# A change to a kernel

A Trainium2 kernel in raw Bass. Each change is traced through the code before it is run; then its result is given, and at the end why.

## The inputs

From the reference program:

~~~python
kernel_name = 'mk_adj_preln_d1_adj_r2_001c57'
_drawn_inputs = setup_inputs
def setup_inputs(seed: int=0):
    np.random.seed(seed)
    _w = jnp.asarray
    def _rec_inputs():
        import jax
        import jax.numpy as jnp
        _gk = jax.random.key(seed)
        x = 7.22e-05 + 1 * jax.random.normal(jax.random.fold_in(_gk, 1), (32, 256, 1024), jnp.float32)
        _a = jax.random.bernoulli(jax.random.fold_in(_gk, 2), 0.03125, (256, 256))
        _a = jnp.logical_or(_a, jnp.swapaxes(_a, -1, -2))
        _a = jnp.logical_or(_a, jnp.eye(256, dtype=bool))
        _af = _a.astype(jnp.float32)
        _af = _af * jax.random.uniform(jax.random.fold_in(_gk, 3), (256, 256), jnp.float32, 0.05, 0.0885215)
        adj = _af
        return (x, adj)
    x, adj = _rec_inputs()
    def _L0_gnn_setup():
        import jax, jax.numpy as jnp
        import numpy as np
        B, S, N = (8, 256, 1024)
        HID = 256
        K = 8
        def _construct_adj(x, k):
            Bn, Sn, Nn = x.shape
            fv = x.mean(axis=1)
            nf = fv / jnp.linalg.norm(fv, axis=1, keepdims=True)
            sim = nf[:, :, None] * nf[:, None, :]
            kk = min(k, Nn - 1)
            _, idx = jax.lax.top_k(sim, kk + 1)
            idx = idx[..., 1:]
            b_ix = jnp.arange(Bn)[:, None, None]
            r_ix = jnp.arange(Nn)[None, :, None]
            adj = jnp.zeros((Bn, Nn, Nn), x.dtype).at[b_ix, r_ix, idx].set(1.0)
            adj = jnp.maximum(adj, jnp.swapaxes(adj, 1, 2))
            d = jnp.arange(Nn)
            adj = adj.at[:, d, d].set(1.0)
            return adj
        def _gc(x, adj, W, b):
            deg = adj.sum(axis=2, keepdims=True)
            deg = jnp.where(deg == 0, jnp.ones_like(deg), deg)
            h = x @ W.T + b
            return jnp.einsum('bij,bjh->bih', adj / deg, h)
        key = jax.random.key(seed)
        k0, k1, k2 = jax.random.split(key, 3)
        x = jax.random.normal(k0, (B, S, N), jnp.float32)
        W1 = jax.random.normal(k1, (HID, S), jnp.float32) * 0.02
        b1 = jnp.zeros((HID,), jnp.float32)
        W2 = jax.random.normal(k2, (S, HID), jnp.float32) * 0.02
        b2 = jnp.zeros((S,), jnp.float32)
        return {'x': x, 'W1': W1, 'b1': b1, 'W2': W2, 'b2': b2}
    _L0_gnn_all = _L0_gnn_setup()
    _L0_gnn_in = {k: v for k, v in _L0_gnn_all.items() if k in ('b1', 'b2')}
    del _L0_gnn_all
    return {'x': x, 'adj': adj, 'L0_gnn_b1': _L0_gnn_in['b1'], 'L0_gnn_b2': _L0_gnn_in['b2']}
def setup_inputs(seed=0):
    import zlib
    import numpy as np
    out = dict(_drawn_inputs(seed))
    spreads = {'L0_gnn_b1': (0.0, 0.341), 'L0_gnn_b2': (0.0, 0.1)}
    factors = {}
    for name, (base, spread) in spreads.items():
        noise = np.random.default_rng([zlib.crc32(name.encode()), seed]).standard_normal(out[name].shape)
        drawn = base * np.exp(spread * noise) if base else spread * noise
        out[name] = jnp.asarray(drawn.astype(out[name].dtype))
    for name, factor in factors.items():
        out[name] = (out[name] * factor).astype(out[name].dtype)
    return out
~~~

## The kernel

This version passes the check below. Parts that the changes do not touch are left out, as marked.

~~~python
from contextlib import ExitStack
import numpy as np
import concourse.bass as bass
from concourse import mybir
F32 = mybir.dt.float32
F32R = mybir.dt.float32r
BF16 = mybir.dt.bfloat16
ALU = mybir.AluOpType
ACT = mybir.ActivationFunctionType
AX_X = mybir.AxisListType.X
P = 128
KF = 2
N = 1024
H = 512
G = 4
RING = 8
LEAD = 6
K_TOP = 8
NCLS = 8
T_MARK = -1e-30
M_MARK = -4.0
PAST = -5.0
BIG = -(2.0 ** 120)
C_COMMON, C_STATIC = 4, 6
D0 = float(K_TOP + 1)
def class_tables():
    bits = [(c & 1, 1 - (c >> 2), (c >> 1) & 1) for c in range(NCLS)]
    pick = np.array([[(1 - zc) * ms + zc * es for _, ms, es in bits] for zc, _, _ in bits], np.float32)
    adj = np.maximum(pick, pick.T)
    own = 1.0 - np.diag(adj)
    return adj, own
COLS = {}
def constants():
    adj, own = class_tables()
# ... lines 35 to 42 stand in the diff
        ("own", np.tile(own[None], (P, 1))),
        ("adj_common", np.tile(adj[None, :, C_COMMON] * D0, (P, 1))),
        ("adj_static", np.tile(adj[None, :, C_STATIC], (P, 1))),
# ... lines 46 to 52 stand in the diff
        COLS[name] = (at, at + a.shape[1])
        at += a.shape[1]
    small = np.concatenate([a for _, a in parts], 1).astype(np.float32)
    mask = np.zeros((P, G, P), np.float32)
    spread = np.zeros((P, G + 1, P), np.float32)
    for j in range(G):
        for c in range(NCLS):
            if c not in (C_COMMON, C_STATIC):
# ... lines 61 to 67 stand in the diff
    LOOPS = NB // RING - 1
    S_WID, T_WID = small.shape[1], staged.shape[1]
    with ExitStack() as ctx:
        def sb(name, shape, dt=F32):
            return ctx.enter_context(nc.sbuf_tensor(name, shape, dt))
        def pb(name, shape, dt=F32):
            return ctx.enter_context(nc.psum_tensor(name, shape, dt))
        def sem(name):
            return ctx.enter_context(nc.semaphore(name))
        xb = sb("xb", [P, RING, KF, N])
        hb = sb("hb", [P, RING, KF, N])
        h_hi = sb("h_hi", [P, KF, N], F32R)
        h_lo = sb("h_lo", [P, KF, N], F32R)
        r = sb("r", [P, KF, N])
# ... lines 82 to 97 stand in the diff
        stats = sb("stats", [P, KF, 2, 6])
        mv = sb("mv", [P, KF, 2])
        std = sb("std", [P, KF])
        rstd = sb("rstd", [P, 2, KF])
        nmean = sb("nmean", [P, 2, KF])
        h_tot = sb("h_tot", [P, RING, KF])
        h_top = sb("h_top", [P, 2, KF])
        h_sta = sb("h_sta", [P, 2, KF])
        best = sb("best", [G, 8])
        first = sb("first", [G, 8])
        cnt = sb("cnt", [P, 1])
        cnt_d = sb("cnt_d", [P, G * NCLS])
        cnt_b = sb("cnt_b", [P, G, NCLS])
        mix = sb("mix", [P, 2, G, NCLS, NCLS])
        deg = sb("deg", [P, G, NCLS])
        rdeg = sb("rdeg", [P, 2, G, NCLS])
        rdeg2 = sb("rdeg2", [P, 2, G])
        src1 = sb("src1", [P, KF, NCLS])
        pre = sb("pre", [P, KF, NCLS])
        src2 = sb("src2", [P, 2, KF, NCLS])
        beta = sb("beta", [P, 2, KF, 2])
# ... lines 119 to 132 stand in the diff
        x_loaded = [sem(f"x_loaded{i}") for i in range(RING)]
        x_stored = [sem(f"x_stored{i}") for i in range(RING)]
        consts_loaded = sem("consts_loaded")
        zeroed = sem("zeroed")
        consts_ready = sem("consts_ready")
        stats_ready = sem("stats_ready")
        std_ready = sem("std_ready")
# ... lines 140 to 154 stand in the diff
        sums_ready = sem("sums_ready")
        src1_ready = sem("src1_ready")
        x1_done = sem("x1_done")
        beta_ready = sem("beta_ready")
        hhi_ready = sem("hhi_ready")
        hlo_ready = sem("hlo_ready")
# ... lines 161 to 167 stand in the diff
        l2_done = sem("l2_done")
        out_ready = sem("out_ready")
        dve_stats = sem("dve_stats")
        dve_rstd = sem("dve_rstd")
        dve_top = sem("dve_top")
        dve_pre = sem("dve_pre")
# ... lines 174 to 179 stand in the diff
        dve_init = sem("dve_init")
        block = ctx.enter_context(nc.Block())
        def slots(eng, slot):
            if LOOPS > 1:
                with eng.Fori(0, LOOPS, 1) as it:
                    for j in range(RING):
# ... lines 186 to 192 left out
        def at(it, j, per, k):
            return it * (RING * per) + (per * j + k)
        def at_group(it, j, per, k):
            return it * (RING // G * per) + (per * (j // G) + k)
        @block.sync
        def _(sp):
            sp.dma_start(xb[:, 0], x[0].rearrange("(k p) n -> p k n", p=P)).then_inc(x_loaded[0], 16)
            sp.dma_start(cst[:], small).then_inc(consts_loaded, 16)
            sp.dma_start(r[:].rearrange("p k n -> p (k n)")[:, 0:T_WID], staged).then_inc(consts_loaded, 16)
# ... lines 202 to 204 left out
            for b in range(1, RING):
                sp.dma_start(xb[:, b], x[b].rearrange("(k p) n -> p k n", p=P)).then_inc(x_loaded[b], 16)
            x_all = x.rearrange("b (k p) n -> p b k n", p=P)
            out_all = out.rearrange("b (k p) n -> p b k n", p=P)
            def slot(it, j, last):
                b = it * RING + j
                sp.wait_ge(out_ready, at(it, j, 4, 8))
# ... lines 212 to 214 left out
                if not last:
                    sp.wait_ge(x_stored[j], it * 16 + 16)
                    nb = it * RING + (j + RING)
                    nxt = x_all[:, nb:nb + 1] if isinstance(nb, int) else x_all[:, bass.ds(nb, 1)]
                    sp.dma_start(xb[:, j:j + 1], nxt).then_inc(x_loaded[j], 16)
            slots(sp, slot)
            for j in range(RING):
# ... lines 222 to 238 stand in the diff
                nc.scalar.activation(h_hi[:, :, n], hb[:, a, :, n], ACT.Copy).then_inc(hhi_ready, 1)
            def relu(it, j, half, m):
                u = 2 * half + m
                par = j % 2
                act.wait_ge(l1_done, at(it, j, 4, u + 1))
                if u == 0:
                    act.wait_ge(beta_ready, at(it, j, 1, 1))
                com = dict(bias=beta[:, par, m, 0:1], scale=1.0 / (D0 * D0))
                if half == 0:
                    nc.scalar.activation(r[:, m, K_TOP + 1:H], ps[u][:, K_TOP + 1:H], ACT.Relu,
                                         accum_out=acc[:, m, 0:1], **com)
                    nc.scalar.activation(r[:, m, 0:1], ps[u][:, 0:1], ACT.Relu,
                                         accum_out=acc[:, m, 1:2], **com)
                    last = nc.scalar.activation(
                        r[:, m, 1:K_TOP + 1], ps[u][:, 1:K_TOP + 1], ACT.Relu, bias=beta[:, par, m, 1:2],
                        scale=rdeg2[:, (j // G) % 2, j % G:j % G + 1],
                        accum_out=src2[:, par, m, C_STATIC:C_STATIC + 1])
                else:
# ... lines 257 to 285 stand in the diff
        @block.gpsimd
        def _(pool):
# ... lines 288 to 296 stand in the diff
                pool.wait_ge(hhi_ready, at(it, j, 2, 2 * k + half + 1))
                nc.gpsimd.tensor_tensor(h_lo[:, :, n], hb[:, a, :, n], h_hi[:, :, n].bitcast(F32),
                                        ALU.subtract).then_inc(hlo_ready, 1)
            def sources(it, j, k):
                t = j + k
                a, par, gp, g = t % RING, t % 2, (t // G) % 2, t % G
                rd = rdeg[:, gp, g]
                pool.wait_ge(sums_ready, at(it, j, 1, k + 1))
                if t % G == 0:
                    pool.wait_ge(deg_ready, at_group(it, t, 1, 1))
                for c, sums in ((slice(0, 4), h_tot[:, a]), (slice(4, 8, 2), h_top[:, par]),
                                (slice(5, 8, 2), h_sta[:, par])):
                    n = len(range(*c.indices(NCLS)))
                    last = nc.gpsimd.tensor_tensor(
                        src1[:, :, c], rd[:, c].unsqueeze(1).broadcast_to([P, KF, n]),
                        sums.unsqueeze(2).broadcast_to([P, KF, n]), ALU.mult)
                last.then_inc(src1_ready, 1)
            def tables(it, j, k):
# ... lines 315 to 325 stand in the diff
                                      c_("adj_common").unsqueeze(1).broadcast_to([P, G, NCLS]))
                nc.gpsimd.tensor_tensor(
                    mx[:, :, :, C_STATIC], c_("adj_static").unsqueeze(1).broadcast_to([P, G, NCLS]),
                    deg[:, :, C_STATIC].unsqueeze(2).broadcast_to([P, G, NCLS]),
                    ALU.mult).then_inc(pool_group, 1)
                pool.wait_ge(pool_group, at_group(it, t, 2, 1))
                nc.gpsimd.tensor_tensor(
                    mx, mx, c_("keep_own").rearrange("p (c s) -> p c s", c=NCLS).unsqueeze(1).broadcast_to(shape),
                    ALU.add).then_inc(pool_group, 1)
                pool.wait_ge(pool_group, at_group(it, t, 2, 2))
                nc.gpsimd.tensor_tensor(
                    mx, mx, rdeg[:, gp].unsqueeze(3).broadcast_to(shape), ALU.mult).then_inc(mix_ready, 1)
            pool.wait_ge(consts_ready, 1)
            for a in range(LEAD):
                sum_chunks(0, 0, a)
# ... lines 341 to 373 stand in the diff
                pe.wait_ge(code_ready, at_group(it, t, 1, 1))
                for half in range(2):
# ... lines 376 to 381 stand in the diff
                t = j + k
                if t % G == 0:
                    pe.wait_ge(cnt_copied, at_group(it, t, 1, 1))
                for half in range(2):
                    n = slice(half * H, half * H + H)
                    last = nc.tensor.matmul(ps_c[:, n], spread[:, t % G], code[:, n], start=True, stop=True)
                last.then_inc(cls_done, 1)
            def class_values(it, j, k):
                pe.wait_ge(src1_ready, at(it, j, 1, k + 1))
                pe.wait_ge(sums_ready, at(it, j, 1, k + 1))
                for m in range(KF):
                    for kf in range(KF):
# ... lines 394 to 456 stand in the diff
            def hold(s, value):
                dve.wait_ge(s, value)
                nc.vector.memset(cell[:], 0.0)
            def moments(it, j, k):
                a = (j + k) % RING
                q = (j + k) // RING
                dve.wait_ge(x_loaded[a], it * 16 + 16 * (q + 1))
                for kf in range(KF):
                    for half in range(2):
                        last = nc.vector.bn_stats(stats[:, kf, half], xb[:, a, kf, half * H:half * H + H])
                last.then_inc(dve_stats, 1)
                hold(dve_stats, at(it, j, 1, k + 1))
                for kf in range(KF):
                    last = nc.vector.bn_aggr(mv[:, kf], stats[:, kf].rearrange("p a b -> p (a b)"))
                last.then_inc(stats_ready, 1)
            def scales(it, j, k):
                a = (j + k) % RING
                dve.wait_ge(std_ready, at(it, j, 1, k + 1))
                nc.vector.reciprocal(rstd[:, a % 2], std[:]).then_inc(dve_rstd, 1)
                dve.wait_ge(dve_rstd, at(it, j, 1, k + 1))
                nc.vector.scalar_tensor_tensor(nmean[:, a % 2], mv[:, :, 0], -1.0, rstd[:, a % 2],
                                               ALU.mult, ALU.mult).then_inc(norm_ready, 1)
            def node_sums(it, j, k):
                t = j + k
                a, par = t % RING, t % 2
                dve.wait_ge(h_ready, at(it, j, 1, k + 1))
                nc.vector.tensor_reduce(h_sta[:, par], hb[:, a, :, 1:K_TOP + 1], AX_X, ALU.add)
                dve.wait_ge(cls_done, at(it, j, 1, k + 1))
# ... lines 485 to 491 stand in the diff
                t = j + k
                par, gp, g = t % 2, (t // G) % 2, t % G
                dve.wait_ge(x1_done, at(it, j, 1, k + 1))
                nc.vector.tensor_tensor(pre[:], X1, bias1[:].unsqueeze(2).broadcast_to([P, KF, NCLS]),
                                        ALU.add).then_inc(dve_pre, 1)
                dve.wait_ge(dve_pre, at(it, j, 1, k + 1))
                nc.vector.tensor_scalar(src2[:, par], pre[:], 0.0, None, ALU.max)
                nc.vector.tensor_tensor(
                    beta[:, par], pre[:, :, C_COMMON:NCLS:2],
                    rdeg[:, gp, g, C_COMMON:NCLS:2].unsqueeze(1).broadcast_to([P, KF, 2]),
                    ALU.mult).then_inc(beta_ready, 1)
            def split_r(it, j, half):
# ... lines 504 to 510 stand in the diff
                nc.vector.tensor_reduce(src2[:, par, :, C_COMMON], acc[:], AX_X, ALU.add).then_inc(dve_acc, 1)
                if g == 0:
                    dve.wait_ge(mix_ready, at_group(it, j, 1, 1))
                dve.wait_ge(dve_acc, at(it, j, 1, 1))
                for kf in range(KF):
                    last = nc.vector.tensor_tensor(
                        prod[:, kf], src2[:, par, kf].unsqueeze(1).broadcast_to([P, NCLS, NCLS]),
# ... lines 518 to 531 stand in the diff
                    half, m = divmod(u, 2)
                    n = slice(half * H, half * H + H)
# ... lines 534 to 563 stand in the diff
                nc.vector.tensor_scalar(onehot[:, gp], ps_c[:], c_("cls"), None, ALU.is_equal, ALU.add,
# ... lines 565 to 596 stand in the diff
            node_sums(0, 0, 0)
            class_biases(0, 0, 0)
# ... lines 599 to 620 stand in the diff
    from concourse.bass_utils import run_bass_kernel_spmd
    small, staged = constants()
    arrays = {
        "x": np.ascontiguousarray(x),
        "w_t": np.ascontiguousarray(np.asarray(adj).T),
        "b1": np.ascontiguousarray(np.asarray(L0_gnn_b1).reshape(KF, P).T),
# ... lines 627 to 631 left out
    ins = [nc.dram_tensor(name, a.shape, F32, kind="ExternalInput").ap() for name, a in arrays.items()]
# ... lines 633 to 636 left out
~~~

## The check

Each version is built for the chip and then run in the instruction-level simulator with its race detector on. The run must end, and the outputs must be finite and agree with the reference within bounds. A version can fail by a data race, a semaphore race, a deadlock, NaN or inf, wrong values, a read of memory that it has not written, or a refusal by the build. The simulator fills memory that was never written with NaN and refuses most reads of bytes that still belong to an earlier tile. The race detector takes semaphore waits and drains, with what follows from them, as order. Queue order serves between TensorE's matmuls and transposes, except in the row-tile case below; on another engine it does not order a compute instruction's write after an earlier compute instruction's read, whatever the distance. It also counts as data races, when nothing orders them, two engines on one PSUM bank and 32-partition quadrant, reads included; two matmuls from different row tiles of one tiling mode into one bank and quadrant; and two Pool instructions in which different Q7 cores both read or both write the same 16 partitions, the cores being counted from each operand's start partition. A wait on an engine's compute instruction covers its earlier compute instructions. Most reads of SBUF or PSUM bytes last written under another tensor's name are refused, padding included.

## Change 1, to the kernel above

~~~diff
--- before.py
+++ after.py
@@ -35,8 +35,9 @@
     keep_own = np.diag(np.where(np.isin(np.arange(NCLS), (C_COMMON, C_STATIC)), 0.0, own))
     row = np.arange(P) % 32
     parts = [
-        ("cls", np.where(row < 16, row % 8, -1.0)[:, None]),
-        ("lo", np.where((row >= 8) & (row < 16), -1.0, 0.0)[:, None]),
+        ("cls", np.where(row < 24, row % 8, -1.0)[:, None]),
+        ("less_hi", np.where((row >= 8) & (row < 24), -1.0, 0.0)[:, None]),
+        ("less_mid", np.where((row >= 16) & (row < 24), -1.0, 0.0)[:, None]),
         ("eps", np.full((P, 1), 1e-5)),
         ("adj", np.tile(adj.reshape(1, -1), (P, 1))),
         ("keep_own", np.tile(keep_own.reshape(1, -1), (P, 1))),
@@ -46,7 +47,6 @@
         ("pick_n", np.array([[float(p % 32 < NCLS and (p // 32) * NCLS + p % 32 == q) for q in range(G * NCLS)]
                              for p in range(P)])),
         ("ones", np.ones((P, P))),
-        ("col", np.tile((np.arange(2 * P - 1) == P - 1)[None], (P, 1))),
     ]
     at = 0
     for name, a in parts:
@@ -61,7 +61,8 @@
                 mask[32 * j + c, j] = BIG
         spread[j, j] = 1.0
         spread[j, G, 32 * j:32 * j + 32] = 1.0
-    staged = np.concatenate([mask.reshape(P, -1), spread.reshape(P, -1)], 1)
+    col = np.tile((np.arange(P + G - 1) == G - 1)[None], (P, 1)).astype(np.float32)
+    staged = np.concatenate([mask.reshape(P, -1), spread.reshape(P, -1), col], 1)
     return small, staged
 def build(nc, x, w_t, b1, b2, small, staged, out):
     NB = x.shape[0]
@@ -82,16 +83,18 @@
         r_hi = sb("r_hi", [P, KF, N], F32R)
         r_lo = sb("r_lo", [P, KF, N], F32R)
         hsum = sb("hsum", [P, N])
+        hsum_hi = sb("hsum_hi", [P, N], F32R)
+        hsum_lo = sb("hsum_lo", [P, N], F32R)
+        col = sb("col", [P, P + G - 1], F32R)
         fv = sb("fv", [G, N + 8])
         code = sb("code", [P, N], BF16)
-        onehot = sb("onehot", [P, 2, N], F32R)
-        junk = sb("junk", [P, N], BF16)
+        onehot = sb("onehot", [P, 2, N], BF16)
         cell = sb("cell", [1, 1])
         w = sb("w", [P, KF, KF * P])
         w_hi = sb("w_hi", [P, KF, KF * P], F32R)
         w_lo = sb("w_lo", [P, KF, KF * P], F32R)
         cst = sb("cst", [P, S_WID])
-        mask = sb("mask", [P, G, P], F32R)
+        mask = sb("mask", [P, G, P], BF16)
         spread = sb("spread", [P, G + 1, P], BF16)
         bias1 = sb("bias1", [P, KF])
         bias2 = sb("bias2", [P, KF])
@@ -119,14 +122,17 @@
         acc = sb("acc", [P, KF, 3])
         prod = sb("prod", [P, KF, NCLS, NCLS])
         src3 = sb("src3", [P, KF, 96 + P])
-        v_hi = sb("v_hi", [P, KF * P], F32R)
-        tab = sb("tab", [P, KF * P], F32R)
+        v_hi = sb("v_hi", [P, KF * P], BF16)
+        v_rest = sb("v_rest", [P, KF * P])
+        v_mid = sb("v_mid", [P, KF * P], BF16)
+        tab = sb("tab", [P, KF * P], BF16)
         ps = [pb(f"ps{u}", [P, H]) for u in range(4)]
         ps_fv = pb("ps_fv", [P, N])
         ps_c = pb("ps_c", [P, N])
         V2 = ps_c[:, 0:KF * P]
         X1 = ps_c[:, KF * P:KF * P + KF * NCLS].rearrange("p (m c) -> p m c", m=KF)
         NBC = ps_c[:, H - G * NCLS:H]
+        junk = r_hi[:, :, H:N]
         def c_(name):
             a, b = COLS[name]
             return cst[:, a:b]
@@ -140,15 +146,17 @@
         norm_ready = sem("norm_ready")
         h_ready = sem("h_ready")
         hsum_ready = sem("hsum_ready")
+        hshi_ready = sem("hshi_ready")
+        hslo_ready = sem("hslo_ready")
         fv_done = sem("fv_done")
         fv_copied = sem("fv_copied")
+        zero_ready = sem("zero_ready")
         code_ready = sem("code_ready")
         spread_done = sem("spread_done")
         onehot_ready = sem("onehot_ready")
         cntd_ready = sem("cntd_ready")
         cnt_done = sem("cnt_done")
         cnt_copied = sem("cnt_copied")
-        mixn_ready = sem("mixn_ready")
         deg_ready = sem("deg_ready")
         mix_ready = sem("mix_ready")
         cls_done = sem("cls_done")
@@ -161,7 +169,7 @@
         l1_done = sem("l1_done")
         r_ready = sem("r_ready")
         rhi_ready = sem("rhi_ready")
-        rlo_ready = sem("rlo_ready")
+        rlo_ready = [sem("rlo_ready0"), sem("rlo_ready1")]
         src3_ready = sem("src3_ready")
         v2_done = sem("v2_done")
         tab_ready = sem("tab_ready")
@@ -174,6 +182,8 @@
         dve_acc = sem("dve_acc")
         dve_prod = sem("dve_prod")
         dve_vhi = sem("dve_vhi")
+        dve_rest = sem("dve_rest")
+        dve_mid = sem("dve_mid")
         dve_deg = sem("dve_deg")
         dve_group = sem("dve_group")
         pool_group = sem("pool_group")
@@ -222,17 +232,25 @@
                 sp.wait_ge(x_stored[j], 16 * (NB // RING))
         @block.scalar
         def _(act):
-            def normalise(it, j, k):
-                a = (j + k) % RING
+            def root(it, j, k):
                 act.wait_ge(stats_ready, at(it, j, 1, k + 1))
                 nc.scalar.activation(std[:], mv[:, :, 1], ACT.Sqrt,
                                      bias=c_("eps")).then_inc(std_ready, 1)
-                act.wait_ge(norm_ready, at(it, j, 1, k + 1))
-                for kf in range(KF):
-                    last = nc.scalar.activation(
-                        hb[:, a, kf], xb[:, a, kf], ACT.Relu, bias=nmean[:, a % 2, kf:kf + 1],
-                        scale=rstd[:, a % 2, kf:kf + 1], accum_out=h_tot[:, a, kf:kf + 1])
-                last.then_inc(h_ready, 1)
+            def normalise(it, j, k, kf):
+                a = (j + k) % RING
+                if kf == 0:
+                    act.wait_ge(norm_ready, at(it, j, 1, k + 1))
+                last = nc.scalar.activation(
+                    hb[:, a, kf], xb[:, a, kf], ACT.Relu, bias=nmean[:, a % 2, kf:kf + 1],
+                    scale=rstd[:, a % 2, kf:kf + 1], accum_out=h_tot[:, a, kf:kf + 1])
+                if kf == KF - 1:
+                    last.then_inc(h_ready, 1)
+            def split_sum(it, j, k):
+                act.wait_ge(hsum_ready, at(it, j, 1, k + 1))
+                nc.scalar.activation(hsum_hi[:], hsum[:], ACT.Copy).then_inc(hshi_ready, 1)
+            def take_sums(it, j, k):
+                act.wait_ge(fv_done, at(it, j, 1, k + G))
+                nc.scalar.activation(fv[:, 0:N], ps_fv[0:G], ACT.Copy).then_inc(fv_copied, 1)
             def split_h(it, j, k, half):
                 a = (j + k) % RING
                 n = slice(half * H, half * H + H)
@@ -257,29 +275,45 @@
                     last = nc.scalar.activation(r[:, m, H:N], ps[u][:], ACT.Relu,
                                                 accum_out=acc[:, m, 2:3], **com)
                 last.then_inc(r_ready, 1)
-            def split_r(it, j, half):
+            def split_r(it, j, half, more):
                 act.wait_ge(r_ready, at(it, j, 4, 2 * half + 2))
+                if half == 1 and more:
+                    act.wait_ge(sums_ready, at(it, j, 1, 2))
                 n = slice(half * H, half * H + H)
                 nc.scalar.activation(r_hi[:, :, n], r[:, :, n], ACT.Copy).then_inc(rhi_ready, 1)
             act.wait_ge(consts_ready, 1)
             for a in range(LEAD):
-                normalise(0, 0, a)
+                root(0, 0, a)
+                normalise(0, 0, a, 0)
+                normalise(0, 0, a, 1)
                 if a == 0:
                     act.wait_ge(h_ready, 1)
                     split_h(0, 0, 0, 0)
                     split_h(0, 0, 0, 1)
+                split_sum(0, 0, a)
+                if a == G - 1:
+                    take_sums(0, 0, 0)
             def slot(it, j, last):
+                more = not (last and j == RING - 1)
+                ahead = not (last and j >= RING - LEAD)
+                if j % G == 2 and not (last and j >= G):
+                    take_sums(it, j, 2)
+                if ahead:
+                    root(it, j, LEAD)
                 relu(it, j, 0, 0)
+                if ahead:
+                    normalise(it, j, LEAD, 0)
                 relu(it, j, 0, 1)
-                split_r(it, j, 0)
+                split_r(it, j, 0, more)
                 relu(it, j, 1, 0)
+                if ahead:
+                    normalise(it, j, LEAD, 1)
                 relu(it, j, 1, 1)
-                split_r(it, j, 1)
-                more = not (last and j == RING - 1)
+                split_r(it, j, 1, more)
                 if more:
                     split_h(it, j, 1, 0)
-                if not (last and j >= RING - LEAD):
-                    normalise(it, j, LEAD)
+                if ahead:
+                    split_sum(it, j, LEAD)
                 if more:
                     split_h(it, j, 1, 1)
             slots(act, slot)
@@ -288,9 +322,16 @@
             def sum_chunks(it, j, k):
                 a = (j + k) % RING
                 pool.wait_ge(h_ready, at(it, j, 1, k + 1))
-                if not (isinstance(it, int) and it == 0 and j + k == 0):
-                    pool.wait_ge(fv_done, at(it, j, 1, k))
                 nc.gpsimd.tensor_tensor(hsum[:], hb[:, a, 0], hb[:, a, 1], ALU.add).then_inc(hsum_ready, 1)
+            def split_sum(it, j, k):
+                pool.wait_ge(hshi_ready, at(it, j, 1, k + 1))
+                nc.gpsimd.tensor_tensor(hsum_lo[:], hsum[:], hsum_hi[:].bitcast(F32),
+                                        ALU.subtract).then_inc(hslo_ready, 1)
+            def split_r(it, j, half):
+                n = slice(half * H, half * H + H)
+                pool.wait_ge(rhi_ready, at(it, j, 2, half + 1))
+                nc.gpsimd.tensor_tensor(r_lo[:, :, n], r[:, :, n], r_hi[:, :, n].bitcast(F32),
+                                        ALU.subtract).then_inc(rlo_ready[half], 1)
             def split_h(it, j, k, half):
                 a = (j + k) % RING
                 n = slice(half * H, half * H + H)
@@ -315,11 +356,7 @@
                 t = j + k
                 gp = (t // G) % 2
                 mx = mix[:, gp]
-                pool.wait_ge(cnt_copied, at_group(it, t, 1, 1))
                 shape = [P, G, NCLS, NCLS]
-                nc.gpsimd.tensor_tensor(
-                    mx, c_("adj").rearrange("p (c s) -> p c s", c=NCLS).unsqueeze(1).broadcast_to(shape),
-                    cnt_b[:].unsqueeze(2).broadcast_to(shape), ALU.mult).then_inc(mixn_ready, 1)
                 pool.wait_ge(deg_ready, at_group(it, t, 1, 1))
                 nc.gpsimd.tensor_tensor(rdeg2[:, gp], rdeg[:, gp, :, C_STATIC], rdeg[:, gp, :, C_STATIC], ALU.mult)
                 nc.gpsimd.tensor_copy(mx[:, :, :, C_COMMON],
@@ -341,33 +378,40 @@
                 if a == 0:
                     split_h(0, 0, 0, 0)
                     split_h(0, 0, 0, 1)
-                if a == G - 1:
-                    tables(0, 0, 0)
+                split_sum(0, 0, a)
+            tables(0, 0, 0)
             sources(0, 0, 0)
             def slot(it, j, last):
                 more = not (last and j == RING - 1)
+                ahead = not (last and j >= RING - LEAD)
+                split_r(it, j, 0)
+                if j % G == G - 1 and not (last and j >= G):
+                    tables(it, j, 1)
                 if more:
                     sources(it, j, 1)
+                if ahead:
+                    sum_chunks(it, j, LEAD)
+                if more:
                     split_h(it, j, 1, 0)
+                if ahead:
+                    split_sum(it, j, LEAD)
+                if more:
                     split_h(it, j, 1, 1)
-                if not (last and j >= RING - LEAD):
-                    sum_chunks(it, j, LEAD)
-                if j % G == 2 and not (last and j >= G):
-                    tables(it, j, 2)
             slots(pool, slot)
         @block.tensor
         def _(pe):
             def column_sums(it, j, k):
                 t = j + k
-                pe.wait_ge(hsum_ready, at(it, j, 1, k + 1))
+                pe.wait_ge(hslo_ready, at(it, j, 1, k + 1))
                 if t % G == 0 and not (isinstance(it, int) and it == 0 and t == 0):
-                    pe.wait_ge(fv_copied, at_group(it, t, 1, 0))
-                a, _ = COLS["col"]
-                col = cst[:, a + P - 1 - t % G:a + 2 * P - 1 - t % G]
+                    pe.wait_ge(zero_ready, at_group(it, t, 1, 0))
+                row = col[:, G - 1 - t % G:G - 1 - t % G + P]
                 for half in range(2):
                     n = slice(half * H, half * H + H)
-                    last = nc.tensor.matmul(ps_fv[:, n], col, hsum[:, n], start=(t % G == 0),
-                                            stop=(t % G == G - 1), skip_group_check=True)
+                    for part in (hsum_hi, hsum_lo):
+                        last = nc.tensor.matmul(
+                            ps_fv[:, n], row, part[:, n], start=(t % G == 0 and part is hsum_hi),
+                            stop=(t % G == G - 1 and part is hsum_lo), skip_group_check=True)
                 last.then_inc(fv_done, 1)
             def spread_group(it, j, k):
                 t = j + k
@@ -376,6 +420,8 @@
                     n = slice(half * H, half * H + H)
                     last = nc.tensor.matmul(ps_c[:, n], spread[:, G], code[:, n], start=True, stop=True)
                 last.then_inc(spread_done, 1)
+            def spread_counts(it, j, k):
+                t = j + k
                 pe.wait_ge(cntd_ready, at_group(it, t, 1, 1))
                 nc.tensor.matmul(NBC, c_("ones"), cnt_d[:], start=True, stop=True).then_inc(cnt_done, 1)
             def spread_batch(it, j, k):
@@ -394,63 +440,75 @@
                         last = nc.tensor.matmul(X1[:, m], w[:, kf, m * P:m * P + P], src1[:, kf],
                                                 start=(kf == 0), stop=(kf == KF - 1))
                 last.then_inc(x1_done, 1)
-            def product(u, hi, lo, last_of_group):
-                half, m = divmod(u, 2)
-                n, mm = slice(half * H, half * H + H), slice(m * P, m * P + P)
+            def product(half, hi, lo, lo_ready, between=None):
+                n = slice(half * H, half * H + H)
+                for part in range(2):
+                    if part:
+                        if between is not None:
+                            between()
+                        pe.wait_ge(*lo_ready)
+                    for m in range(KF):
+                        mm = slice(m * P, m * P + P)
+                        for kf in range(KF):
+                            for wt, mov in (((w_hi, lo),) if part else ((w_hi, hi), (w_lo, hi))):
+                                nc.tensor.matmul(ps[2 * half + m][:], wt[:, kf, mm], mov[:, kf, n],
+                                                 start=(part == 0 and kf == 0 and wt is w_hi), stop=False,
+                                                 skip_group_check=True)
+            def layer1(it, j, half):
+                n = slice(half * H, half * H + H)
+                pe.wait_ge(hhi_ready, at(it, j, 2, half + 1))
+                pe.wait_ge(out_ready, at(it, j, 4, 2 * half + 2))
+                product(half, h_hi, h_lo, (hlo_ready, at(it, j, 2, half + 1)))
+                for m in range(KF):
+                    nc.tensor.matmul(ps[2 * half + m][:], mask[:, j % G], onehot[:, (j // G) % 2, n],
+                                     start=False, stop=True, skip_group_check=True).then_inc(l1_done, 1)
+            def layer2(it, j, half):
+                pe.wait_ge(rhi_ready, at(it, j, 2, half + 1))
+                product(half, r_hi, r_lo, (rlo_ready[half], at(it, j, 1, 1)),
+                        (lambda: class_terms(it, j)) if half == 1 else None)
+            def class_terms(it, j):
+                pe.wait_ge(src3_ready, at(it, j, 1, 1))
+                a = 96 - 32 * (j % G)
                 for kf in range(KF):
-                    for i, (wt, mov) in enumerate(((w_hi, hi), (w_hi, lo), (w_lo, hi))):
-                        nc.tensor.matmul(ps[u][:], wt[:, kf, mm], mov[:, kf, n],
-                                         start=(kf == 0 and i == 0), stop=False)
-            def layer1(it, j):
-                for u in range(4):
-                    half, m = divmod(u, 2)
-                    n = slice(half * H, half * H + H)
-                    if m == 0:
-                        pe.wait_ge(hlo_ready, at(it, j, 2, half + 1))
-                    pe.wait_ge(out_ready, at(it, j, 4, u + 1))
-                    product(u, h_hi, h_lo, False)
-                    nc.tensor.matmul(ps[u][:], mask[:, j % G], onehot[:, (j // G) % 2, n],
-                                     start=False, stop=True).then_inc(l1_done, 1)
-            def layer2(it, j):
-                for u in range(4):
-                    half, m = divmod(u, 2)
-                    if m == 0:
-                        pe.wait_ge(rlo_ready, at(it, j, 2, half + 1))
-                    product(u, r_hi, r_lo, False)
-                    if u == 2:
-                        pe.wait_ge(src3_ready, at(it, j, 1, 1))
-                        a = 96 - 32 * (j % G)
-                        for kf in range(KF):
-                            last = nc.tensor.matmul(V2, src3[:, kf, a:a + P], w[:, kf],
-                                                    start=(kf == 0), stop=(kf == KF - 1))
-                        last.then_inc(v2_done, 1)
+                    last = nc.tensor.matmul(V2, src3[:, kf, a:a + P], w[:, kf],
+                                            start=(kf == 0), stop=(kf == KF - 1))
+                last.then_inc(v2_done, 1)
+            def add_terms(it, j):
                 pe.wait_ge(tab_ready, at(it, j, 1, 1))
                 for u in range(4):
                     half, m = divmod(u, 2)
                     n = slice(half * H, half * H + H)
                     nc.tensor.matmul(ps[u][:], tab[:, m * P:m * P + P], onehot[:, (j // G) % 2, n],
-                                     start=False, stop=True).then_inc(l2_done, 1)
+                                     start=False, stop=True, skip_group_check=True).then_inc(l2_done, 1)
             pe.wait_ge(consts_ready, 1)
             for a in range(G):
                 column_sums(0, 0, a)
             spread_group(0, 0, 0)
+            column_sums(0, 0, G)
+            spread_counts(0, 0, 0)
             spread_batch(0, 0, 0)
-            for a in range(G, LEAD):
-                column_sums(0, 0, a)
             class_values(0, 0, 0)
             def slot(it, j, last):
                 more = not (last and j == RING - 1)
+                grouped = j % G == G - 1 and not (last and j >= G)
+                if not (last and j >= RING - LEAD + 1):
+                    column_sums(it, j, LEAD - 1)
+                layer1(it, j, 0)
                 if more:
                     pe.wait_ge(beta_ready, at(it, j, 1, 1))
+                    if grouped:
+                        spread_group(it, j, 1)
+                    else:
+                        spread_batch(it, j, 1)
+                layer1(it, j, 1)
+                if grouped:
+                    spread_counts(it, j, 1)
                     spread_batch(it, j, 1)
-                layer1(it, j)
+                layer2(it, j, 0)
                 if more:
                     class_values(it, j, 1)
-                layer2(it, j)
-                if not (last and j >= RING - LEAD):
-                    column_sums(it, j, LEAD)
-                if j % G == 2 and not (last and j >= G):
-                    spread_group(it, j, 2)
+                layer2(it, j, 1)
+                add_terms(it, j)
             slots(pe, slot)
         @block.vector
         def _(dve):
@@ -485,7 +543,7 @@
                 for kf in range(KF):
                     if kf > 0:
                         dve.wait_ge(dve_top, at(it, j, 1, k + 1))
-                    last = nc.vector.scalar_tensor_tensor(junk[:], ps_c[:], 4.0, hb[:, a, kf], ALU.is_lt,
+                    last = nc.vector.scalar_tensor_tensor(junk, ps_c[:], 4.0, hb[:, a, kf], ALU.is_lt,
                                                           ALU.mult, accum_out=h_top[:, par, kf:kf + 1])
                     last.then_inc(dve_top if kf == 0 else sums_ready, 1)
             def class_biases(it, j, k):
@@ -504,7 +562,7 @@
                 n = slice(half * H, half * H + H)
                 dve.wait_ge(rhi_ready, at(it, j, 2, half + 1))
                 nc.vector.tensor_tensor(r_lo[:, :, n], r[:, :, n], r_hi[:, :, n].bitcast(F32),
-                                        ALU.subtract).then_inc(rlo_ready, 1)
+                                        ALU.subtract).then_inc(rlo_ready[half], 1)
             def class_terms(it, j):
                 par, gp, g = j % 2, (j // G) % 2, j % G
                 dve.wait_ge(r_ready, at(it, j, 4, 4))
@@ -518,14 +576,19 @@
                         mix[:, gp, g], ALU.mult)
                 last.then_inc(dve_prod, 1)
                 dve.wait_ge(dve_prod, at(it, j, 1, 1))
-                for dup in range(2):
+                for dup in range(3):
                     last = nc.vector.tensor_reduce(src3[:, :, 96 + 8 * dup:104 + 8 * dup], prod[:], AX_X, ALU.add)
                 last.then_inc(src3_ready, 1)
             def table(it, j):
                 dve.wait_ge(v2_done, at(it, j, 1, 1))
                 nc.vector.tensor_copy(v_hi[:], V2).then_inc(dve_vhi, 1)
                 dve.wait_ge(dve_vhi, at(it, j, 1, 1))
-                nc.vector.scalar_tensor_tensor(tab[:], v_hi[:].bitcast(F32), c_("lo"), V2,
+                nc.vector.scalar_tensor_tensor(v_rest[:], v_hi[:], c_("less_hi"), V2,
+                                               ALU.mult, ALU.add).then_inc(dve_rest, 1)
+                dve.wait_ge(dve_rest, at(it, j, 1, 1))
+                nc.vector.tensor_copy(v_mid[:], v_rest[:]).then_inc(dve_mid, 1)
+                dve.wait_ge(dve_mid, at(it, j, 1, 1))
+                nc.vector.scalar_tensor_tensor(tab[:], v_mid[:], c_("less_mid"), v_rest[:],
                                                ALU.mult, ALU.add).then_inc(tab_ready, 1)
             def finish(it, j):
                 for u in range(4):
@@ -534,30 +597,32 @@
                     dve.wait_ge(l2_done, at(it, j, 4, u + 1))
                     nc.vector.scalar_tensor_tensor(xb[:, j, m, n], ps[u][:], bias2[:, m:m + 1],
                                                    xb[:, j, m, n], ALU.add, ALU.add).then_inc(out_ready, 1)
-            def top_nodes(it, j, k):
-                t = j + k
-                n_step = [0]
-                def link(ins):
-                    n_step[0] += 1
+            def top_nodes(it, j, k, part):
+                t = j + k
+                def link(ins, n):
                     ins.then_inc(dve_group, 1)
-                    hold(dve_group, at_group(it, t, TOP_STEPS, n_step[0]))
-                dve.wait_ge(fv_done, at(it, j, 1, k + G))
-                nc.vector.memset(first[:], PAST)
-                nc.vector.memset(fv[:, N:], PAST)
-                if not (isinstance(it, int) and it == 0 and t == 0):
-                    dve.wait_ge(cls_done, at(it, j, 1, k))
-                nc.vector.tensor_scalar(code[0:G], ps_fv[0:G], 0.0, 4.0, ALU.is_equal, ALU.add)
-                link(nc.vector.tensor_copy(fv[:, 0:N], ps_fv[0:G]))
-                nc.vector.tensor_scalar(code[0:G, 1:K_TOP + 1], code[0:G, 1:K_TOP + 1], 2.0, None,
-                                        ALU.add).then_inc(fv_copied, 1)
-                link(nc.vector.max(best[:], fv[:, 0:N]))
-                link(nc.vector.tensor_copy(first[:, 0:1], best[:, 0:1]))
-                link(nc.vector.match_replace(fv[:], first[:], fv[:], T_MARK))
-                link(nc.vector.max(best[:], fv[:, 0:N]))
-                link(nc.vector.match_replace(fv[:, 0:N], best[:], fv[:, 0:N], M_MARK))
-                nc.vector.scalar_tensor_tensor(code[0:G], fv[:, 0:N], 0.0, code[0:G], ALU.min,
-                                               ALU.add).then_inc(code_ready, 1)
-            def group_tables(it, j, k):
+                    hold(dve_group, at_group(it, t, 5, n))
+                if part == 0:
+                    if not (isinstance(it, int) and it == 0 and t == 0):
+                        dve.wait_ge(cls_done, at(it, j, 1, k))
+                    nc.vector.memset(first[:], PAST)
+                    nc.vector.memset(fv[:, N:], PAST)
+                    hold(fv_copied, at_group(it, t, 1, 1))
+                    link(nc.vector.max(best[:], fv[:, 0:N]), 1)
+                    link(nc.vector.tensor_copy(first[:, 0:1], best[:, 0:1]), 2)
+                    link(nc.vector.match_replace(fv[:], first[:], fv[:], T_MARK), 3)
+                else:
+                    link(nc.vector.max(best[:], fv[:, 0:N]), 4)
+                    nc.vector.tensor_scalar(code[0:G], ps_fv[0:G], 0.0, 4.0, ALU.is_equal,
+                                            ALU.add).then_inc(zero_ready, 1)
+                    nc.vector.match_replace(fv[:, 0:N], best[:], fv[:, 0:N], M_MARK)
+                    dve.wait_ge(zero_ready, at_group(it, t, 1, 1))
+                    nc.vector.tensor_scalar(code[0:G, 1:K_TOP + 1], code[0:G, 1:K_TOP + 1], 2.0, None,
+                                            ALU.add).then_inc(dve_group, 1)
+                    dve.wait_ge(dve_group, at_group(it, t, 5, 5))
+                    nc.vector.scalar_tensor_tensor(code[0:G], fv[:, 0:N], 0.0, code[0:G], ALU.min,
+                                                   ALU.add).then_inc(code_ready, 1)
+            def group_onehot(it, j, k):
                 t = j + k
                 gp = (t // G) % 2
                 dve.wait_ge(spread_done, at_group(it, t, 1, 1))
@@ -565,32 +630,42 @@
                                         accum_out=cnt[:]).then_inc(onehot_ready, 1)
                 dve.wait_ge(onehot_ready, at_group(it, t, 1, 1))
                 nc.vector.tensor_scalar(cnt_d[:], c_("pick_n"), cnt[:], None, ALU.mult).then_inc(cntd_ready, 1)
+            def group_degrees(it, j, k):
+                t = j + k
+                gp = (t // G) % 2
+                shape = [P, G, NCLS, NCLS]
                 dve.wait_ge(cnt_done, at_group(it, t, 1, 1))
                 nc.vector.tensor_copy(cnt_b[:].rearrange("p g c -> p (g c)"), NBC).then_inc(cnt_copied, 1)
-                dve.wait_ge(mixn_ready, at_group(it, t, 1, 1))
+                dve.wait_ge(cnt_copied, at_group(it, t, 1, 1))
+                nc.vector.tensor_tensor(
+                    mix[:, gp], c_("adj").rearrange("p (c s) -> p c s", c=NCLS).unsqueeze(1).broadcast_to(shape),
+                    cnt_b[:].unsqueeze(2).broadcast_to(shape), ALU.mult).then_inc(dve_deg, 1)
+                dve.wait_ge(dve_deg, at_group(it, t, 3, 1))
                 nc.vector.tensor_reduce(deg[:], mix[:, gp], AX_X, ALU.add).then_inc(dve_deg, 1)
-                dve.wait_ge(dve_deg, at_group(it, t, 2, 1))
+                dve.wait_ge(dve_deg, at_group(it, t, 3, 2))
                 nc.vector.tensor_tensor(deg[:], deg[:], c_("own").unsqueeze(1).broadcast_to([P, G, NCLS]),
                                         ALU.add).then_inc(dve_deg, 1)
-                dve.wait_ge(dve_deg, at_group(it, t, 2, 2))
+                dve.wait_ge(dve_deg, at_group(it, t, 3, 3))
                 nc.vector.reciprocal(rdeg[:, gp], deg[:]).then_inc(deg_ready, 1)
-            TOP_STEPS = 6
             nc.vector.memset(code[:], 0.0).then_inc(zeroed, 1)
             nc.vector.memset(src3[:], 0.0).then_inc(zeroed, 1)
             dve.wait_ge(consts_loaded, 16 * 5)
             flat = r[:].rearrange("p k n -> p (k n)")
             nc.vector.tensor_copy(mask[:].rearrange("p g n -> p (g n)"), flat[:, 0:G * P])
-            nc.vector.tensor_copy(spread[:].rearrange("p g n -> p (g n)"), flat[:, G * P:T_WID])
+            nc.vector.tensor_copy(spread[:].rearrange("p g n -> p (g n)"), flat[:, G * P:(2 * G + 1) * P])
+            nc.vector.tensor_copy(col[:], flat[:, (2 * G + 1) * P:T_WID])
             nc.vector.tensor_copy(w_hi[:], w[:]).then_inc(dve_init, 1)
             dve.wait_ge(dve_init, 1)
             nc.vector.tensor_tensor(w_lo[:], w[:], w_hi[:].bitcast(F32), ALU.subtract).then_inc(out_ready, 4)
             dve.wait_ge(out_ready, 4)
-            nc.vector.memset(junk[:], 0.0).then_inc(consts_ready, 1)
+            nc.vector.memset(cell[:], 0.0).then_inc(consts_ready, 1)
             for a in range(G):
                 moments(0, 0, a)
                 scales(0, 0, a)
-            top_nodes(0, 0, 0)
-            group_tables(0, 0, 0)
+            top_nodes(0, 0, 0, 0)
+            top_nodes(0, 0, 0, 1)
+            group_onehot(0, 0, 0)
+            group_degrees(0, 0, 0)
             for a in range(G, LEAD):
                 moments(0, 0, a)
                 scales(0, 0, a)
@@ -599,22 +674,24 @@
             def slot(it, j, last):
                 more = not (last and j == RING - 1)
                 ahead = not (last and j >= RING - LEAD)
-                if more:
-                    node_sums(it, j, 1)
                 if ahead:
                     moments(it, j, LEAD)
-                split_r(it, j, 0)
-                if ahead:
                     scales(it, j, LEAD)
+                if j % G == G - 1 and not (last and j >= G):
+                    group_onehot(it, j, 1)
+                    group_degrees(it, j, 1)
+                if more:
+                    node_sums(it, j, 1)
+                if j % G == 2 and not (last and j >= G):
+                    top_nodes(it, j, 2, 0)
+                class_terms(it, j)
+                split_r(it, j, 1)
                 if more:
                     class_biases(it, j, 1)
-                split_r(it, j, 1)
-                class_terms(it, j)
                 table(it, j)
                 finish(it, j)
                 if j % G == 2 and not (last and j >= G):
-                    top_nodes(it, j, 2)
-                    group_tables(it, j, 2)
+                    top_nodes(it, j, 2, 1)
             slots(dve, slot)
 def kernel(x, adj, L0_gnn_b1, L0_gnn_b2):
     import concourse.bacc as bacc
~~~

### Trace

1. The diff in order.
   - Constants: `cls` covers rows 0–23, `less_hi`/`less_mid` replace `lo`, and `col` moves into `staged`.
   - Buffers: `hsum_hi`, `hsum_lo` and `col` (F32R) are new. `onehot`, `mask`, `v_hi` and `tab` become BF16, `v_rest` and `v_mid` are new, and `junk` aliases `r_hi[:, :, H:N]`.
   - Semaphores: `hshi_ready`, `hslo_ready`, `zero_ready`, `dve_rest` and `dve_mid` are new; `rlo_ready` becomes two; `mixn_ready` goes.
   - ScalarE: `normalise` is split, and `split_sum` and `take_sums` are added.
   - Pool: `sum_chunks` loses its `fv_done` wait; `split_sum` and half 0 of `split_r` are added; `tables` loses the count product.
   - TensorE: two-part column sums, `spread_counts` split off, products in two parts, and a new slot order.
   - VectorE: three duplicates in `src3`, a three-way table split, `top_nodes` in two parts, `group_onehot`/`group_degrees`, and a new slot order.

2. Constants and the table. Is the three-way split arithmetically right? On rows 0–7 both factors are 0, so `tab` is V2 rounded to BF16. On rows 8–15 `v_rest` is V2 − hi and `tab` is its BF16 rounding. On rows 16–23 `tab` is V2 − hi − mid. `src3` is filled at 96..119, and the window `a = 96 - 32 * (j % G)` puts 24 rows at 32g. `pick_n` counts only `p % 32 < NCLS`, so nothing is counted three times. Each DVE read-after-write has its wait (`dve_vhi`, `dve_rest`, `dve_mid`). Only one operand, V2, comes from PSUM.

3. `col`: the staged width is 512 + 640 + 131 = 1283 of the 2048 columns of `r`. The spread slice ends at (2G+1)·128 = 1152 and `col` takes 131, matching `[P, P + G - 1]`. For t%4 = 0 the window starts at 3 and its one lies at window column 0; for t%4 = 3 it starts at 0 and its one is at column 3. The row is correct.

4. `junk` as `r_hi` half 1. Does DVE's write meet PE's reads? `node_sums` in slot j follows `finish(j-1)`, which waits for all of `l2_done`. ScalarE's half-1 write waits `sums_ready` at j+2, which is the second junk write of batch j+1. Slot 31 has no `node_sums`, and slot 30 already waited for the last one. The operand is [P,2,512] beside [P,1024] inputs. Element counts agree, but the Trainium skill does not say whether the builder accepts differing shapes.

5. The new column-sum path needs the lifetime of `hsum_hi` and `hsum_lo`. Writers and readers:
   - ScalarE: `act.wait_ge(hsum_ready, at(it, j, 1, k + 1))`, then writes `hsum_hi`.
   - Pool: `pool.wait_ge(hshi_ready, ...)`, reads `hsum` and `hsum_hi`, writes `hsum_lo`.
   - TensorE: `pe.wait_ge(hslo_ready, at(it, j, 1, k + 1))`, reads both, increments `fv_done`.

   Middle trip, slot j: ScalarE writes batch j+6 after `relu(it, j, 1, 1)` waited for `l1_done`. TensorE issued `column_sums(it, j, LEAD - 1)` for batch j+5 before that layer 1. TensorE's reads are therefore covered in the steady state.

6. First trips, in the prologue. For batch 0, `hslo_ready` reaches 1 and TensorE begins four matmuls reading `hsum_hi` and `hsum_lo`. For batch 1, ScalarE runs `root`, `normalise`, then `split_sum(0, 0, 1)`, waiting `hsum_ready` ≥ 2. That comes from Pool's `sum_chunks(0, 0, 1)`, whose only wait is `h_ready` ≥ 2. `h_ready` comes from ScalarE, which waited on DVE's `norm_ready`; DVE waited on `x_loaded` and `std_ready`. None of these contains a wait on `fv_done`.
   The first ScalarE wait on TensorE is `take_sums` at `a == G - 1`, after `split_sum(0, 0, 3)`. So the batch 1 write of `hsum_hi` is unordered with TensorE's batch 0 read. Pool's batch 1 write of `hsum_lo` is unordered in the same way.

7. Could another line supply the order? The removed `pool.wait_ge(fv_done, at(it, j, 1, k))` would have: Pool's batch 1 sum would have followed batch 0's matmuls, and ScalarE would inherit that through `hsum_ready`. Nothing in its place waits on TensorE. Pool's own `hsum` has the same hole: `split_sum(0, 0, 0)` reads it and `sum_chunks(0, 0, 1)` writes it, and no one waits on `hslo_ready` except TensorE. Queue order on Pool does not order that write after the read.

8. Does the prologue finish? TensorE runs `column_sums` 0–3, `spread_group(0, 0, 0)`, then `column_sums(0, 0, G)` before `spread_counts`. The fifth sum needs `hslo_ready` ≥ 5. That needs `hshi_ready` 5, `hsum_ready` 5, `h_ready` 5, and so `norm_ready` 5 and `stats_ready` 5, from DVE's `moments(0, 0, 4)`. DVE's order is four `moments`/`scales`, `top_nodes`, `group_onehot`, `group_degrees`, and only then `for a in range(G, LEAD)`. `group_degrees` waits `cnt_done` ≥ 1, raised only by `spread_counts`, queued behind the fifth column sum. This is a closed cycle, and the run cannot end.

9. Remaining places, briefly. PSUM groups: each `ps[2 * half + m]` starts once, on `w_hi` with `part == 0`, and the interleaved m values lie in separate banks. `out_ready` for half h needs 4j + 2h + 2, given by the initial 4 plus the finished units. `rlo_ready[half]` gets one increment per slot from one engine each, matching `at(it, j, 1, 1)`. `zero_ready` for batch 8 needs 2, raised by part 1 of `top_nodes` in slot 2, ahead of slot 3's column sum. No further fault appears there.

10. Two faults hold on every schedule. The race is met first in execution: it stands between batches 0 and 1, when ScalarE and Pool overwrite the sum buffers without order against their batch 0 readers. The wait cycle closes only after batch 3 is summed and the group's one-hot is made. If the detector reports accesses as they happen, the data race is what shows; if it reports only after a completed run, the hang would show instead. The forecast is a data race on `hsum`, `hsum_hi` or `hsum_lo`, with deadlock the close second.

Verdict before the run: it fails with a data race (chance of passing: 2 in 100).

### Result

The version was refused by the build.

~~~text
AssertionError: ran out of SBUF while allocating tensor tab (dt.bfloat16[128, 256]); need 512B, have 32B (base=229312, top=229344)
  line 711, in kernel: build(nc, *ins, out)
  line 128, in build: tab = sb("tab", [P, KF * P], BF16)
  line 73, in sb: return ctx.enter_context(nc.sbuf_tensor(name, shape, dt))
~~~

## Trying a fix

`tab` needs 512 bytes per partition, but 229344 − 229312 leaves 32, so 480 are missing. The change adds 8192 for `hsum_hi` and `hsum_lo`, 524 for `col`, 1024 for `v_rest` and 512 for `v_mid`; its savings are smaller. `v_hi` is dead once `dve_rest` is reached, so it can hold the middle part: dropping `v_mid` frees exactly 512. The build hid steps 6 to 8: the sum buffers need the `fv_done` wait, and, with VectorE's order kept, the fifth column sum must follow `spread_counts`. Another race: `src3_ready` now precedes the `X1` read in `class_biases`, so the `V2` matmul may write that bank meanwhile. Moving `class_biases` ahead of `class_terms` restores the order. The `junk` instruction also gets inputs of its output's shape.

~~~diff
--- before.py
+++ after.py
@@ -125,5 +125,4 @@
         v_hi = sb("v_hi", [P, KF * P], BF16)
         v_rest = sb("v_rest", [P, KF * P])
-        v_mid = sb("v_mid", [P, KF * P], BF16)
         tab = sb("tab", [P, KF * P], BF16)
         ps = [pb(f"ps{u}", [P, H]) for u in range(4)]
@@ -323,4 +322,6 @@
                 a = (j + k) % RING
                 pool.wait_ge(h_ready, at(it, j, 1, k + 1))
+                if not (isinstance(it, int) and it == 0 and j + k == 0):
+                    pool.wait_ge(fv_done, at(it, j, 1, k))
                 nc.gpsimd.tensor_tensor(hsum[:], hb[:, a, 0], hb[:, a, 1], ALU.add).then_inc(hsum_ready, 1)
             def split_sum(it, j, k):
@@ -485,7 +486,7 @@
                 column_sums(0, 0, a)
             spread_group(0, 0, 0)
-            column_sums(0, 0, G)
             spread_counts(0, 0, 0)
             spread_batch(0, 0, 0)
+            column_sums(0, 0, G)
             class_values(0, 0, 0)
             def slot(it, j, last):
@@ -544,5 +545,6 @@
                     if kf > 0:
                         dve.wait_ge(dve_top, at(it, j, 1, k + 1))
-                    last = nc.vector.scalar_tensor_tensor(junk, ps_c[:], 4.0, hb[:, a, kf], ALU.is_lt,
+                    last = nc.vector.scalar_tensor_tensor(junk, ps_c[:].rearrange("p (k n) -> p k n", k=KF), 4.0,
+                                                          hb[:, a, kf].rearrange("p (k n) -> p k n", k=KF), ALU.is_lt,
                                                           ALU.mult, accum_out=h_top[:, par, kf:kf + 1])
                     last.then_inc(dve_top if kf == 0 else sums_ready, 1)
@@ -587,7 +589,7 @@
                                                ALU.mult, ALU.add).then_inc(dve_rest, 1)
                 dve.wait_ge(dve_rest, at(it, j, 1, 1))
-                nc.vector.tensor_copy(v_mid[:], v_rest[:]).then_inc(dve_mid, 1)
+                nc.vector.tensor_copy(v_hi[:], v_rest[:]).then_inc(dve_mid, 1)
                 dve.wait_ge(dve_mid, at(it, j, 1, 1))
-                nc.vector.scalar_tensor_tensor(tab[:], v_mid[:], c_("less_mid"), v_rest[:],
+                nc.vector.scalar_tensor_tensor(tab[:], v_hi[:], c_("less_mid"), v_rest[:],
                                                ALU.mult, ALU.add).then_inc(tab_ready, 1)
             def finish(it, j):
@@ -685,8 +687,8 @@
                 if j % G == 2 and not (last and j >= G):
                     top_nodes(it, j, 2, 0)
+                if more:
+                    class_biases(it, j, 1)
                 class_terms(it, j)
                 split_r(it, j, 1)
-                if more:
-                    class_biases(it, j, 1)
                 table(it, j)
                 finish(it, j)
~~~

`tab` now starts at 228800 and ends at 229312, under 229344, and no SBUF tensor follows it. The `fv_done` wait covers all three sum buffers, and in a middle slot its count comes from the column sum that opens the same slot. The prologue no longer closes a cycle. What remains uncertain is the three-dimensional `junk` output with its accumulator, the reduced-precision operands, and a further race that the refused build has hidden. Chance of passing: 72 in 100.

The patched version passed the check.

The pass confirms that `tab` fits and that no race or wait cycle remains in the simulator; the patched version was not run on a chip. No run tested the three ordering hunks or the `junk` shapes alone. The patch cures the shortage. It gives up the fifth column sum ahead of `spread_counts`, and `class_terms` now follows the wait on `x1_done`. A `beta_ready` wait before TensorE's V2 matmul would also serve.

## Why change 1 failed

The deciding rule is capacity: the SBUF tensors of a partition have to fit in what the build leaves below its top, and `tab` is merely the last of them. The Trainium skill's SBUF page gives 224 KiB less 16 KiB of scratch. Before the change, smaller totals protected these lines. The build refuses the version, so no program exists.

The second rule is that two engines on one PSUM bank and quadrant need an order even at disjoint columns. V2 and X1 share a bank, and the old VectorE order put the X1 read before `src3_ready`.

The trace in hindsight. No step added up SBUF. Step 1 listed `hsum_hi`, `hsum_lo`, `col`, `v_rest` and `v_mid` as new and went on, assuming that they fit. All `sb` shapes are printed. Even unpadded they come to 213060 B with `tab`, against 229376 − 16384 = 212992 from the Trainium skill.

Step 10 and the verdict weighed only faults of a run and left out a refusal by the build. The race of steps 6 and 7 and the cycle of step 8 follow from the code but were not run. The patched version has neither: it restores the `fv_done` wait in `sum_chunks` and issues `column_sums(0, 0, G)` after `spread_batch(0, 0, 0)`.

Step 9's "No further fault appears there" is false. TensorE's V2 write waits only for `src3_ready`, which VectorE raises before `class_biases` reads X1 in the same bank. This race was not run either.

To carry over. When a change adds or enlarges SBUF tensors in a kernel that nearly fills a partition, add up every tensor in bytes against 224 KiB less the 16 KiB scratch before tracing semaphores. A bare sum above that limit cannot fit; one just below it may still fail, because padding counts too and the top in this message is 32 bytes under 224 KiB.
